# Edge MLP stage: how the first hidden tile of a pair reaches the node matmul, with the buffers and semaphores around it

A Trainium2 kernel in raw Bass, reviewed for correctness before it was run.

## The reference

~~~python
import numpy as np
import jax
import jax.numpy as jnp
def _softmax(x, axis=-1):
    return jax.nn.softmax(x, axis=axis)
def _gelu(x):
    return jax.nn.gelu(x, approximate=True)
def _silu(x):
    return jax.nn.silu(x)
def _sigmoid(x):
    return jax.nn.sigmoid(x)
def _layernorm(x, axis=-1, eps=1e-05):
    m = jnp.mean(x, axis=axis, keepdims=True)
    v = jnp.var(x, axis=axis, keepdims=True)
    return (x - m) / jnp.sqrt(v + eps)
def _scatter_add(tgt, idx, src, axis=0):
    return tgt.at[idx].add(src)
def _segment_sum(src, seg, n):
    return jax.ops.segment_sum(src, seg, n)
kernel_name = 'mk_gnn_preln_d2_gnn_r32_505172'
def setup_inputs(seed: int=0):
    np.random.seed(seed)
    _w = jnp.asarray
    def _rec_inputs():
        import jax
        import jax.numpy as jnp
        _gk = jax.random.key(seed)
        x = -0.0006008 + 1.001 * jax.random.normal(jax.random.fold_in(_gk, 1), (3125, 256), jnp.float32)
        src = jax.random.randint(jax.random.fold_in(_gk, 2), (50000,), 0, 3125, jnp.int32)
        dst = jnp.minimum((3125 * jax.random.uniform(jax.random.fold_in(_gk, 3), (50000,)) ** 2.0).astype(jnp.int32), 99999)
        _o = jnp.argsort(dst, stable=True)
        src = src[_o]
        dst = dst[_o]
        edge_attr_16 = 0.000130101 + 1.00012 * jax.random.normal(jax.random.fold_in(_gk, 12), (50000, 16), jnp.float32)
        return (x, src, dst, edge_attr_16)
    x, src, dst, edge_attr_16 = _rec_inputs()
    def _L0_gnn_setup():
        import jax, jax.numpy as jnp
        import numpy as np
        N, NODE_DIM, EDGE_DIM, HIDDEN, E = (10000, 256, 16, 512, 10000)
        key = jax.random.key(seed)
        ks = jax.random.split(key, 12)
        def lin(kw, kb, fan_in, fan_out):
            bound = 1.0 / np.sqrt(fan_in)
            W = jax.random.uniform(kw, (fan_in, fan_out), jnp.float32, -bound, bound)
            b = jax.random.uniform(kb, (fan_out,), jnp.float32, -bound, bound)
            return (W, b)
        node_features = jax.random.normal(ks[0], (N, NODE_DIM), jnp.float32)
        edge_index = jax.random.randint(ks[1], (2, E), 0, N, jnp.int32)
        edge_features = jax.random.normal(ks[2], (E, EDGE_DIM), jnp.float32)
        mW1, mb1 = lin(ks[3], ks[4], 2 * NODE_DIM + EDGE_DIM, HIDDEN)
        mW2, mb2 = lin(ks[5], ks[6], HIDDEN, NODE_DIM)
        uW1, ub1 = lin(ks[7], ks[8], 2 * NODE_DIM, HIDDEN)
        uW2, ub2 = lin(ks[9], ks[10], HIDDEN, NODE_DIM)
        return {'node_features': node_features, 'edge_index': edge_index, 'edge_features': edge_features, 'mW1': mW1, 'mb1': mb1, 'mW2': mW2, 'mb2': mb2, 'uW1': uW1, 'ub1': ub1, 'uW2': uW2, 'ub2': ub2}
    _L0_gnn_all = _L0_gnn_setup()
    _L0_gnn_in = {k: v for k, v in _L0_gnn_all.items() if k in ('mW1', 'mb1', 'mW2', 'mb2', 'uW1', 'ub1', 'uW2', 'ub2')}
    del _L0_gnn_all
    def _L1_gnn_setup():
        import jax, jax.numpy as jnp
        import numpy as np
        N, E = (50000, 25000)
        IN_C, HID_C, OUT_C = (256, 256, 256)
        def _gcn_prep(edge_index, n_nodes):
            src = jnp.concatenate([edge_index[0], jnp.arange(n_nodes, dtype=edge_index.dtype)])
            dst = jnp.concatenate([edge_index[1], jnp.arange(n_nodes, dtype=edge_index.dtype)])
            deg = jax.ops.segment_sum(jnp.ones_like(dst, dtype=jnp.float32), dst, num_segments=n_nodes)
            deg_inv_sqrt = jnp.where(deg > 0, jax.lax.rsqrt(jnp.maximum(deg, 1.0)), 0.0)
            norm = deg_inv_sqrt[src] * deg_inv_sqrt[dst]
            return (src, dst, norm)
        def _gcn_layer(x, src, dst, norm, W, b, n_nodes):
            h = x @ W
            msg = h[src] * norm[:, None]
            out = jax.ops.segment_sum(msg, dst, num_segments=n_nodes)
            return out + b
        key = jax.random.key(seed)
        ks = jax.random.split(key, 8)
        x_piece = jax.random.normal(ks[0], (N, IN_C), dtype=jnp.float32)
        edge_index_piece = jax.random.randint(ks[1], (2, E), 0, N, dtype=jnp.int64)
        batch = jnp.zeros((N,), dtype=jnp.int64)
        def glorot(k, fan_in, fan_out):
            s = jnp.sqrt(6.0 / (fan_in + fan_out)).astype(jnp.float32)
            return jax.random.uniform(k, (fan_in, fan_out), jnp.float32, -s, s)
        return {'x_piece': x_piece, 'edge_index_piece': edge_index_piece, 'batch': batch, 'W1': glorot(ks[2], IN_C, HID_C), 'b1': jnp.zeros((HID_C,), jnp.float32), 'W2': glorot(ks[3], HID_C, HID_C), 'b2': jnp.zeros((HID_C,), jnp.float32), 'W3': glorot(ks[4], HID_C, OUT_C), 'b3': jnp.zeros((OUT_C,), jnp.float32)}
    _L1_gnn_all = _L1_gnn_setup()
    _L1_gnn_in = {k: v for k, v in _L1_gnn_all.items() if k in ('W1', 'b1', 'W2', 'b2', 'W3', 'b3')}
    del _L1_gnn_all
    return {'x': x, 'src': src, 'dst': dst, 'edge_attr_16': edge_attr_16, 'L0_gnn_mW1': _L0_gnn_in['mW1'], 'L0_gnn_mb1': _L0_gnn_in['mb1'], 'L0_gnn_mW2': _L0_gnn_in['mW2'], 'L0_gnn_mb2': _L0_gnn_in['mb2'], 'L0_gnn_uW1': _L0_gnn_in['uW1'], 'L0_gnn_ub1': _L0_gnn_in['ub1'], 'L0_gnn_uW2': _L0_gnn_in['uW2'], 'L0_gnn_ub2': _L0_gnn_in['ub2'], 'L1_gnn_W1': _L1_gnn_in['W1'], 'L1_gnn_b1': _L1_gnn_in['b1'], 'L1_gnn_W2': _L1_gnn_in['W2'], 'L1_gnn_b2': _L1_gnn_in['b2'], 'L1_gnn_W3': _L1_gnn_in['W3'], 'L1_gnn_b3': _L1_gnn_in['b3']}
def reference(x, src, dst, edge_attr_16, L0_gnn_mW1, L0_gnn_mb1, L0_gnn_mW2, L0_gnn_mb2, L0_gnn_uW1, L0_gnn_ub1, L0_gnn_uW2, L0_gnn_ub2, L1_gnn_W1, L1_gnn_b1, L1_gnn_W2, L1_gnn_b2, L1_gnn_W3, L1_gnn_b3):
    import jax
    import jax.numpy as jnp
    def _L0_gnn_ref(node_features, edge_index, edge_features, mW1, mb1, mW2, mb2, uW1, ub1, uW2, ub2):
        import jax, jax.numpy as jnp
        import numpy as np
        N, NODE_DIM, EDGE_DIM, HIDDEN, E = (10000, 256, 16, 512, 10000)
        i_idx = edge_index[0]
        j_idx = edge_index[1]
        node_i = node_features[i_idx]
        node_j = node_features[j_idx]
        msg_input = jnp.concatenate([node_i, node_j, edge_features], axis=-1)
        h = jax.nn.relu(msg_input @ mW1 + mb1)
        messages = h @ mW2 + mb2
        aggregated = jax.ops.segment_sum(messages, i_idx, num_segments=node_features.shape[0])
        update_input = jnp.concatenate([node_features, aggregated], axis=-1)
        u = jax.nn.relu(update_input @ uW1 + ub1)
        updated = u @ uW2 + ub2
        return node_features + updated
    def _L1_gnn_ref(x_piece, edge_index_piece, batch, W1, b1, W2, b2, W3, b3):
        import jax, jax.numpy as jnp
        import numpy as np
        N, E = (50000, 25000)
        IN_C, HID_C, OUT_C = (256, 256, 256)
        def _gcn_prep(edge_index, n_nodes):
            src = jnp.concatenate([edge_index[0], jnp.arange(n_nodes, dtype=edge_index.dtype)])
            dst = jnp.concatenate([edge_index[1], jnp.arange(n_nodes, dtype=edge_index.dtype)])
            deg = jax.ops.segment_sum(jnp.ones_like(dst, dtype=jnp.float32), dst, num_segments=n_nodes)
            deg_inv_sqrt = jnp.where(deg > 0, jax.lax.rsqrt(jnp.maximum(deg, 1.0)), 0.0)
            norm = deg_inv_sqrt[src] * deg_inv_sqrt[dst]
            return (src, dst, norm)
        def _gcn_layer(x, src, dst, norm, W, b, n_nodes):
            h = x @ W
            msg = h[src] * norm[:, None]
            out = jax.ops.segment_sum(msg, dst, num_segments=n_nodes)
            return out + b
        n_nodes = x_piece.shape[0]
        src, dst, norm = _gcn_prep(edge_index_piece, n_nodes)
        x = _gcn_layer(x_piece, src, dst, norm, W1, b1, n_nodes)
        x = jax.nn.gelu(x)
        x = _gcn_layer(x, src, dst, norm, W2, b2, n_nodes)
        x = jax.nn.gelu(x)
        x = _gcn_layer(x, src, dst, norm, W3, b3, n_nodes)
        return x
    edge_index = jnp.stack([src, dst])
    batch0 = jnp.zeros((3125,), jnp.int32)
    h = jnp.maximum(_layernorm(x, axis=-1), 0.0)
    x = x + _L0_gnn_ref(h, edge_index, edge_attr_16, L0_gnn_mW1, L0_gnn_mb1, L0_gnn_mW2, L0_gnn_mb2, L0_gnn_uW1, L0_gnn_ub1, L0_gnn_uW2, L0_gnn_ub2)
    h = jnp.maximum(_layernorm(x, axis=-1), 0.0)
    x = x + _L1_gnn_ref(h, edge_index, batch0, L1_gnn_W1, L1_gnn_b1, L1_gnn_W2, L1_gnn_b2, L1_gnn_W3, L1_gnn_b3)
    return x
_drawn_inputs = setup_inputs
def setup_inputs(seed=0):
    import zlib
    import numpy as np
    out = dict(_drawn_inputs(seed))
    spreads = {'L1_gnn_b1': (0.0, 0.342), 'L1_gnn_b2': (0.0, 0.1), 'L1_gnn_b3': (0.0, 0.1)}
    factors = {'edge_attr_16': 3.519, 'L0_gnn_mb1': 4.29, 'L0_gnn_ub1': 8.0, 'L0_gnn_ub2': 3.463}
    for name, (base, spread) in spreads.items():
        noise = np.random.default_rng([zlib.crc32(name.encode()), seed]).standard_normal(out[name].shape)
        drawn = base * np.exp(spread * noise) if base else spread * noise
        out[name] = jnp.asarray(drawn.astype(out[name].dtype))
    for name, factor in factors.items():
        out[name] = (out[name] * factor).astype(out[name].dtype)
    return out
~~~

## The kernel before

This version passed the check below.

Parts that the change does not touch are left out, as marked.

~~~python
from contextlib import ExitStack
import concourse.bass as bass
from concourse import mybir
P = 128
ALU = mybir.AluOpType
ACT = mybir.ActivationFunctionType
AX = mybir.AxisListType
F32 = mybir.dt.float32
BF16 = mybir.dt.bfloat16
F16 = mybir.dt.float16
U16 = mybir.dt.uint16
F32R = mybir.dt.float32r
I32 = mybir.dt.int32
N = 3125
E = 50000
D = 256
HID = 512
EF = 16
NW = -(-N // P)
NPAD = NW * P
TAIL = N - (NW - 1) * P
EPS = 1e-5
CH = 7
COLS = 392
BLOCKS = COLS // CH
FULLP = E // COLS
EVENP = FULLP // 16 * 16
LASTC = E - FULLP * COLS
PADKEY = NW * P
WINS = NW + 1
CHK = 7
CW = 458
CK_MUL = 1145
CK_SHIFT = 19
BINS = WINS * CHK
BUCKETS = NW * CHK
PAIRS = E // (2 * P) + NW
NT = 2 * PAIRS
FREE = 2 * -(-E // (2 * P))
NS = -(-(-(-E // P) + NW * CHK) // 8) * 8
LT = NT + 2
BANKS = 4
HG = 5
KT = -(-NT // P)
KP = -(-PAIRS // P)
HS = NS // 2
EARLY_U = 4
FIRST_KT = -(-HS // P)
assert FIRST_KT <= KT == 4
RING = 4
LEAD = 4
SPLITS = 6
ROW = 2 + SPLITS * EF // 2
EW = SPLITS * EF
LC = 4
assert NT % LC == 0
RAWW, OUTS = 6, 4
CHUNK = 512
CHUNKS = N // CHUNK
PER = CHUNK // P
HEAVY = 4096
# ... lines 62 to 71 left out
class Names:
    def __init__(self, nc, stack):
        self.nc, self.stack = nc, stack
    def sb(self, name, shape, dt=F32):
        return self.stack.enter_context(self.nc.sbuf_tensor(name, shape, dt))
    def ps(self, name, shape, dt=F32):
        return self.stack.enter_context(self.nc.psum_tensor(name, shape, dt))
    def sem(self, name):
        return self.stack.enter_context(self.nc.semaphore(name))
# ... lines 81 to 87 left out
def sort_and_embed(nc, io, dr, keep):
    TLAG = 3
    with ExitStack() as stack:
# ... lines 91 to 96 left out
        FILL = (NT - FREE) // 2 * ROW
        EARLY = (WINS + CHK + 6) * COLS + 2 * (CH + 3) * BINS + 2 * FILL
# ... lines 99 to 116 left out
        X = early32[:, 0:(CH + 1) * BINS].rearrange("p (s w c) -> p s w c", s=CH + 1, w=WINS)
# ... lines 118 to 122 left out
        U = g.sb("U", [P, 2, CH, BINS], BF16)
# ... lines 124 to 134 left out
        G = g.sb("G", [P, WINS])
# ... lines 136 to 319 left out
        def _(pool):
            for n in range(2):
                nc.gpsimd.memset(key[n][:, :], PADKEY).then_inc(set_up, 1)
            nc.gpsimd.memset(feat[:, :, :, :], 0.0).then_inc(set_up, 1)
            nc.gpsimd.iota(iota_i[:, :], [[1, P]], base=0, channel_multiplier=0).then_inc(set_up, 1)
            nc.gpsimd.iota(part_i[:, :], [[0, 1]], base=0, channel_multiplier=1).then_inc(set_up, 1)
            nc.gpsimd.iota(bins_i[:, :], [[1, BINS]], base=0, channel_multiplier=0).then_inc(set_up, 1)
# ... lines 327 to 433 left out
        def _(dve):
# ... lines 435 to 491 left out
            HP = CHK * 2 * CH
# ... lines 493 to 548 left out
            def lower_parts(k):
                dve.wait_ge(mid2_ready, k + 1)
                f16 = ring16[:, k % RING, :, :]
                v.tensor_tensor(f16[:, :, 4 + 5 * EF:4 + 6 * EF], rest[:, k % 2, :, :],
                                f16[:, :, 4 + 3 * EF:4 + 4 * EF], ALU.subtract).then_inc(payload, 1)
            def targets_of(k):
                if k >= 2:
# ... lines 556 to 568 left out
            def layer_norm():
# ... lines 570 to 573 left out
                link(v.tensor_copy(we_part[0][:, :], we[:, :]))
                link(v.tensor_tensor(we_r[:, :], we[:, :], we_part[0][:, :], ALU.subtract))
                link(v.tensor_copy(we_part[1][:, :], we_r[:, :]))
                v.tensor_tensor(we_part[2][:, :], we_r[:, :], we_part[1][:, :], ALU.subtract).then_inc(we_parts, 1)
                dve.wait_ge(std_ready, 1)
                v.reciprocal(rstd[:, :], std[:, :]).then_inc(ln_ready, 1)
# ... lines 580 to 582 left out
            LASTB = BUCKETS - 1
            HS = NS // 2
# ... lines 585 to 596 left out
            def tables(k):
# ... lines 598 to 603 left out
                if k == 7:
# ... lines 605 to 608 left out
                    link(v.scalar_tensor_tensor(out=keep.going_on[:, 1:PAIRS], in0=block_of[:, 0:PAIRS - 1], scalar=1.0,
                                                in1=block_of[:, 1:PAIRS], op0=ALU.add, op1=ALU.subtract))
                    v.tensor_tensor(same[0:HP, :, :], G[0:HP, :].unsqueeze(2).to_broadcast([HP, WINS, CHK]),
                                    same_ck[0:HP, :].unsqueeze(1).to_broadcast([HP, WINS, CHK]), ALU.mult
# ... lines 613 to 623 left out
                if k == 11:
                    link(v.tensor_copy(n_f, last_i))
                    link(v.tensor_tensor(n_f, n_f, first_f, ALU.subtract))
                    link(v.tensor_scalar(some, tot_row, 0.0, None, ALU.is_gt))
                if k == 12:
                    link(v.scalar_tensor_tensor(out=n_f, in0=n_f, scalar=1.0, in1=some, op0=ALU.add, op1=ALU.mult))
                    link(v.tensor_tensor_scan(end_f, n_f, n_f, 0.0, ALU.add, ALU.max))
                if k == 13:
                    link(v.tensor_copy(keep.ends[:, 0:LASTB], end_f[0:1, 0:LASTB]))
                    link(v.memset(keep.ends[:, LASTB:BUCKETS], NS))
                    link(v.tensor_tensor(first_f, first_f, end_f, ALU.subtract))
                if k == 14:
                    link(v.tensor_tensor(first_f, first_f, n_f, ALU.add))
                    link(v.tensor_tensor(turn_tile[:, 0:LASTB], first_f[:, 1:BUCKETS], first_f[:, 0:LASTB],
                                         ALU.subtract))
                    link(v.tensor_tensor(turn_ck[:, 0:LASTB], ck_row[:, 1:BUCKETS], ck_row[:, 0:LASTB], ALU.subtract))
                if 15 <= k < 17:
                    column(end_f, k - 15, 0)
# ... lines 642 to 663 left out
                if 26 <= k < 28:
                    n = k - 26
                    dve.wait_ge(tables_done, 7 + n)
                    v.tensor_scalar(keep.step_at[:, n * HS:(n + 1) * HS], pH[:, 0:HS], float(CW), None, ALU.mult
                                    ).then_inc(tables_ready, 1)
                if k == 28:
# ... lines 670 to 675 left out
            for k in range(BLOCKS):
# ... lines 677 to 692 left out
                if odd == 0 and 0 <= s - 1 < NW:
                    w = s - 1
                    dve.wait_ge(a_hi, w + 1)
                    v.tensor_tensor(a_part(w, 1), pA[:, :], a_part(w, 0).bitcast(F32), ALU.subtract).then_inc(a_lo, 1)
                if odd == 0 and 0 <= s < NW:
                    dve.wait_ge(h_ready, s + 1)
# ... lines 699 to 707 left out
        def _(pe):
            mm = nc.tensor.matmul
            HP = CHK * 2 * CH
# ... lines 711 to 716 left out
            pe.wait_ge(g_ready, 1)
            mm(sum_all, ones[0:HP, :], G[0:HP, :], start=True, stop=True).then_inc(sums_done, 1)
            pe.wait_ge(x_ready, CH)
            for n in range(4):
                mm(pP[:, n * HID:n * HID + 2 * BINS], ones[0:HP, :],
                   X[0:HP, 2 * n:2 * n + 2, :, :].rearrange("p s w c -> p (s w c)"), start=True, stop=False,
                   skip_group_check=True)
            pe.wait_ge(x_ready, CH + 2)
            for n in range(4):
                m = 2 if n < 3 else 1
                last = mm(pP[:, n * HID:n * HID + m * BINS], ones[0:1, :],
                          start_x[0:1, 0:m, :, :].rearrange("p s w c -> p (s w c)"), start=False, stop=False,
                          skip_group_check=True)
            last.then_inc(first_done, 1)
            def before(k):
                pe.wait_ge(u_ready, CH * (k + 1))
                for j in range(CH):
                    last = mm(first_rows[j], before16[:, :], U[:, k % 2, j, :], start=False, stop=False,
                              skip_group_check=True)
                last.then_inc(before_done, 1)
            def move_on(k):
                pe.wait_ge(ranked, CH * (k + 1))
                for j in range(CH):
                    last = mm(first_rows[j], upto16[:, :], U[:, k % 2, j, :], start=False, stop=False,
                              skip_group_check=True)
                last.then_inc(moved_on, 1)
            LASTB = BUCKETS - 1
            HS = NS // 2
            def step_row(n, q):
                for m in range(2):
                    size = min(P, LASTB - m * P)
                    left = ones[0:size, :] if q == 0 else spread[0:size, m, q - 1, :]
                    last = mm(pH[:, 0:HS], left, ended[0:size, m, n * HS:(n + 1) * HS], start=(m == 0), stop=(m == 1))
                last.then_inc(tables_done, 1)
            def tables(k):
                if k == 6:
                    pe.wait_ge(tables_ready, 1)
                    mm(pH[:, 0:PAIRS], ones[0:NW - 1, :], ended_w, start=True, stop=True).then_inc(tables_done, 1)
                if k == 8:
                    pe.wait_ge(tables_ready, 2)
                    mm(pH[:, 0:BINS], ones[0:HP, :], same[0:HP, :, :].rearrange("p w c -> p (w c)"), start=True,
                       stop=True).then_inc(tables_done, 1)
                if 21 <= k < 27:
                    q, n = divmod(k - 21, 2)
                    pe.wait_ge(tables_ready, 3 + k - 21)
                    step_row(n, q)
            def count_targets(k):
                pe.wait_ge(oh_ready, (1 + CH) * (k + 1))
                for t in range(CH):
                    rhs = onehot_dst[:, k % 2, :, t:t + 1].rearrange("p b t -> p (b t)")
                    last = mm(in_degree, onehot_lo[:, k % 2, t, :], rhs, start=False, stop=False,
                              skip_group_check=True)
                last.then_inc(deg_done, 1)
            def known_part(w):
# ... lines 771 to 777 left out
            for k in range(BLOCKS):
# ... lines 779 to 785 left out
                if k + 1 < BLOCKS:
                    move_on(k)
                else:
                    pe.wait_ge(ranked, CH * BLOCKS)
                if k >= TLAG + 1:
# ... lines 791 to 810 left out
                if odd == 1 and 0 <= s < NW:
                    if s == 0:
                        pe.wait_ge(w_in, 48)
                    if s >= 1:
                        pe.wait_ge(a_lo, s)
                    mm(pA[:, :], ones[0:1, :], b1[0:1, :], start=True, stop=False)
                    pe.wait_ge(ht_ready, s + 1)
                    for n in range(2):
                        last = mm(pA[:, :], hT[:, s % 2, n * P:(n + 1) * P], w1[:, n, :], start=False, stop=(n == 1))
                    last.then_inc(a_done, 1)
                    known_part(s)
                tables(k)
            for k in range(BLOCKS - TLAG - 1, BLOCKS):
                count_targets(k)
def edge_mlp(nc, io, dr, keep):
    with ExitStack() as stack:
        g = Names(nc, stack)
        LCS = 4
        BR = 8
        GRP = 4
        QUADS = NT // LC
        OHQ = 4
        WHOLE, SPLIT = 3, 2
        rows = g.sb("rows", [P, LCS, LC, ROW])
        rows_i = rows[:, :, :, :].rearrange("p s t w -> p (s t w)").bitcast(I32).rearrange(
            "p (s t w) -> p s t w", s=LCS, t=LC)
        rows16 = rows[:, :, :, :].rearrange("p s t w -> p (s t w)").bitcast(BF16).rearrange(
            "p (s t w) -> p s t w", s=LCS, t=LC)
        brow = g.sb("brow", [P, BR, HID])
        oh = g.sb("oh", [P, OHQ, LC, P], F32R)
        oh_upper = oh[:, :, :, :].rearrange("p s t k -> p (s t k)").bitcast(BF16).rearrange(
            "p (s t k two) -> p s t k two", s=OHQ, t=LC, two=2)
        turned = g.sb("turned", [P, 2, 2 * P], F32R)
        turned_e = g.sb("turned_e", [EW, 2, 2 * P], BF16)
        pre = g.sb("pre", [P, 2, 2 * HID])
        whole = g.sb("hid_whole", [P, WHOLE, HID])
        upper = g.sb("hid_upper", [P, SPLIT, HID], F32R)
        lower = g.sb("hid_lower", [P, SPLIT, HID], F32R)
        ub2 = g.sb("ub2", [P, D])
        iota_i = g.sb("iota_cw_i", [P, CW], I32)
        ends_after = g.sb("ends_after", [P, NW])
        pair_m = g.sb("pair_m", [P, KP])
        col_f = brow[:, 0:2, :].rearrange("p s n -> p (s n)")[:, 0:2 * NT].rearrange("p (q t) -> p q t", q=2)
        cols_i = keep.cols[:, :, :].rearrange("p t w -> p (t w)").bitcast(I32).rearrange("p (t w) -> p t w", w=2)
        pT32 = [keep.pC[:, n * HID:(n + 1) * HID] for n in range(2)]
        pT = [t.bitcast(BF16) for t in pT32]
        pE = [keep.pC[:, 2 * HID:4 * HID], keep.pSU[:, :]]
        pN = [g.ps(f"pNode{n}", [P, HID]) for n in range(2)]
        cols_copied = g.sem("cols_copied")
        rows_in = [g.sem(f"rows_in{n}") for n in range(LCS)]
        b_in = [g.sem(f"b_in{n}") for n in range(BR)]
        oh_ready = g.sem("oh_ready2")
        turn_done = g.sem("turn_done")
        turn_copied = g.sem("turn_copied")
        edge_done = g.sem("edge_done")
        pre_ready = g.sem("pre_ready")
        whole_ready = g.sem("whole_ready")
        upper_ready = g.sem("upper_ready")
        lower_ready = g.sem("lower_ready")
        node_done = g.sem("node_done")
        sums_ready = g.sem("sums_ready")
        ub_in = g.sem("ub_in")
        ub_added = g.sem("ub_added")
        ids_ready = g.sem("ids_ready")
        col_ready = g.sem("col_ready")
        lists_done = g.sem("lists_done")
        lists_copied = g.sem("lists_copied")
        consts = g.sem("consts_e")
        chosen_ready = g.sem("chosen_ready")
        block = stack.enter_context(nc.Block(no_gpsimd_drain=True))
        @block.sync
        def _(sp):
            for m in range(QUADS):
                if m >= LCS:
                    sp.wait_ge(pre_ready, 2 * (m - LCS + 1))
                    sp.wait_ge(cols_copied, m - LCS + 1)
                sp.dma_start(rows[:, m % LCS, :, :], dr.src_list[:, m * LC:(m + 1) * LC, :]
                             ).then_inc(rows_in[m % LCS], 16)
                if m == LCS:
                    sp.dma_start(ub2[:, :], io["L0_gnn_ub2"].partition_broadcast(P)).then_inc(ub_in, 16)
            sp.wait_ge(edge_done, PAIRS)
# ... lines 892 to 897 left out
            for w in range(EARLY_U):
                sp.dma_start(keep.low[:, 2 * w:2 * w + 2, 0:D], dr.U[w, :, :].rearrange("p (b n) -> p b n", b=2)
                             ).then_inc(keep.h_in[0 if w < HG else 1], 16)
        @block.gpsimd
        def _(pool):
            nc.gpsimd.iota(iota_i[:, :], [[1, CW]], base=0, channel_multiplier=0).then_inc(ids_ready, 1)
            for t in range(NT):
                m, j = divmod(t, LC)
# ... lines 906 to 925 left out
        def _(pe):
            mm = nc.tensor.matmul
            at = blocks_of(nc, pe, keep.pair_at, 0, GRP)
            def turn(p):
# ... lines 930 to 933 left out
                for n in range(2):
                    nc.tensor.transpose(pT[p % 2][:, n * P:(n + 1) * P], oh_upper[:, q % OHQ, j + n, :, 1],
                                        keep.ident16[:, :])
                for n in range(2):
                    last = nc.tensor.transpose(pT[p % 2][0:EW, (2 + n) * P:(3 + n) * P],
                                               rows16[:, q % LCS, j + n, 4:4 + EW], keep.ident16[:, :])
                last.then_inc(turn_done, 1)
            def edge(p):
                pe.wait_ge(turn_copied, p + 1)
                if p >= 2:
                    pe.wait_ge(pre_ready, p - 1)
                for n in range(2):
                    to = pE[p % 2][:, n * HID:(n + 1) * HID]
                    mm(to, turned_e[:, p % 2, n * P:(n + 1) * P], keep.we[:, :], start=True, stop=False)
                    for k in range(2):
                        last = mm(to, turned[:, p % 2, n * P:(n + 1) * P],
                                  keep.A[:, 2 * HID + k * HID:][:, bass.ds(at[p], HID)], start=False, stop=(k == 1))
                last.then_inc(edge_done, 1)
            def node(p):
                q, j = divmod(2 * p, LC)
                if p >= 2:
                    pe.wait_ge(sums_ready, p)
                pe.wait_ge(whole_ready, p + 1)
                mm(pN[p % 2][:, :], oh[:, q % OHQ, j, :].bitcast(F32), whole[:, p % WHOLE, :], start=True, stop=False)
                pe.wait_ge(upper_ready, p + 1)
                mm(pN[p % 2][:, :], oh[:, q % OHQ, j + 1, :], upper[:, p % SPLIT, :], start=False, stop=False)
                pe.wait_ge(lower_ready, p + 1)
                mm(pN[p % 2][:, :], oh[:, q % OHQ, j + 1, :], lower[:, p % SPLIT, :], start=False, stop=True
                   ).then_inc(node_done, 1)
            def turn_degrees():
                pe.wait_ge(turn_copied, PAIRS)
                for m in range(KP):
                    size = min(P, PAIRS - m * P)
                    last = nc.tensor.transpose(pT32[0][0:size, m * P:(m + 1) * P], keep.pair_deg[:, m * P:m * P + size],
                                               keep.ident[:, :])
                last.then_inc(lists_done, 1)
            def turn_lists():
                pe.wait_ge(col_ready, 2)
                pe.wait_ge(pre_ready, PAIRS)
                for m in range(KT):
                    for q in range(2):
                        size = min(P, NT - m * P)
                        at = q * HID + m * P
                        last = nc.tensor.transpose(pE[1][0:size, at:at + P], col_f[:, q, m * P:m * P + size],
                                                   keep.ident[:, :])
                last.then_inc(lists_done, 1)
            def open_banks():
                pe.wait_ge(lists_copied, KP)
                pe.wait_ge(consts, KT + 2)
                for to in (pT32[0][:, 0:CW], pT32[1][:, 0:CW], pE[0][:, 0:CW], pE[0][:, HID:HID + CW]):
                    mm(to, keep.fresh[:, 0:P], keep.fresh[:, 0:CW], start=True, stop=True)
            def gather_first():
                pe.wait_ge(lists_copied, KP + 4)
# ... lines 987 to 1003 left out
                    turn_lists()
                if i == PAIRS + 2:
                    open_banks()
                    gather_first()
                if i % GRP == 0 and 0 < i < PAIRS:
                    at.update(blocks_of(nc, pe, keep.pair_at, i, min(GRP, PAIRS - i)))
        @block.scalar
        def _(act):
            for i in range(PAIRS + 2):
                if i < PAIRS:
                    act.wait_ge(turn_done, i + 1)
                    if i >= 2:
                        act.wait_ge(edge_done, i - 1)
                    nc.scalar.activation(turned[:, i % 2, :], pT[i % 2][:, 0:2 * P], ACT.Copy,
                                         accum_out=keep.pair_deg[:, i:i + 1])
                    nc.scalar.copy(turned_e[:, i % 2, :], pT[i % 2][0:EW, 2 * P:4 * P]).then_inc(turn_copied, 1)
                p = i - 2
                if p >= 0:
                    act.wait_ge(pre_ready, p + 1)
                    if p >= WHOLE:
                        act.wait_ge(node_done, p - WHOLE + 1)
                    nc.scalar.activation(whole[:, p % WHOLE, :], pre[:, p % 2, 0:HID], ACT.Relu
                                         ).then_inc(whole_ready, 1)
                    if p >= SPLIT:
                        act.wait_ge(node_done, p - SPLIT + 1)
                    nc.scalar.activation(upper[:, p % SPLIT, :], pre[:, p % 2, HID:2 * HID], ACT.Relu
                                         ).then_inc(upper_ready, 1)
            act.wait_ge(edge_done, PAIRS)
            act.wait_ge(lists_done, 1)
            for m in range(KP):
                size = min(P, PAIRS - m * P)
                nc.scalar.copy(keep.degT[0:size, m, :], pT32[0][0:size, m * P:(m + 1) * P]).then_inc(lists_copied, 1)
            act.wait_ge(lists_done, 2)
            full, size = KT - 1, NT - (KT - 1) * P
            for q in range(2):
                nc.scalar.copy(keep.turned_full(q),
                               pE[1][:, q * HID:q * HID + full * P].rearrange("p (m k) -> p m k", m=full)
                               ).then_inc(lists_copied, 1)
                nc.scalar.copy(keep.turned(q, full)[0:size, :], pE[1][0:size, q * HID + full * P:q * HID + KT * P]
                               ).then_inc(lists_copied, 1)
            act.wait_ge(lists_copied, KP + 4)
        @block.vector
        def _(dve):
            v = nc.vector
            v.memset(keep.sums[:, 0:HID], 0.0).then_inc(sums_ready, 1)
            at = {}
            def one_hots(q):
                dve.wait_ge(rows_in[q % LCS], 16 * (q // LCS + 1))
                if q >= OHQ:
                    dve.wait_ge(node_done, 2 * (q - OHQ) + 2)
                v.tensor_tensor(oh[:, q % OHQ, :, :], keep.iota[:, :].unsqueeze(1).to_broadcast([P, LC, P]),
                                rows[:, q % LCS, :, 0].unsqueeze(2).to_broadcast([P, LC, P]), ALU.is_equal
                                ).then_inc(oh_ready, 1)
            def add_target(p):
                dve.wait_ge(edge_done, p + 1)
                for t in (2 * p, 2 * p + 1):
                    dve.wait_ge(b_in[t % BR], 16 * (t // BR + 1))
                if p >= 2:
                    dve.wait_ge(whole_ready, p - 1)
                    dve.wait_ge(upper_ready, p - 1)
                    dve.wait_ge(lower_ready, p - 1)
                at_row = (2 * p) % BR
                v.tensor_tensor(pre[:, p % 2, :], pE[p % 2][:, :],
                                brow[:, at_row:at_row + 2, :].rearrange("p t n -> p (t n)"), ALU.add
                                ).then_inc(pre_ready, 1)
            def lower_part(p):
                dve.wait_ge(upper_ready, p + 1)
                if p >= SPLIT:
                    dve.wait_ge(node_done, p - SPLIT + 1)
                v.scalar_tensor_tensor(out=lower[:, p % SPLIT, :], in0=pre[:, p % 2, HID:2 * HID], scalar=0.0,
                                       in1=upper[:, p % SPLIT, :].bitcast(F32), op0=ALU.max, op1=ALU.subtract
                                       ).then_inc(lower_ready, 1)
            def add_pair(p):
                if p % GRP == 0:
                    first = max(p - 1, 0)
                    at.update(blocks_of(nc, dve, keep.pair_at, first, min(p + GRP, PAIRS) - first))
                dve.wait_ge(node_done, p + 1)
                dve.wait_ge(sums_ready, p + 1)
                v.scalar_tensor_tensor(out=keep.sums[:, bass.ds(at[p], HID)],
                                       in0=keep.sums[:, bass.ds(at[max(p - 1, 0)], HID)],
                                       scalar=keep.going_on[:, p:p + 1], in1=pN[p % 2][:, :],
                                       op0=ALU.mult, op1=ALU.add).then_inc(sums_ready, 1)
            def constants():
                link = keep.link
                for m in range(KT):
                    v.tensor_scalar(keep.part_m[:, m:m + 1], keep.part[:, :], float(m * P), None, ALU.add
                                    ).then_inc(consts, 1)
                link(v.memset(keep.fresh[:, :], 0.0))
                v.tensor_copy(keep.fresh[:, CW:CW + P], keep.ident16[:, :]).then_inc(consts, 1)
                for m in range(KP):
                    link(v.tensor_scalar(pair_m[:, m:m + 1], keep.part[:, :], float(m * P), 2.0, ALU.add, ALU.mult))
                    link(v.tensor_scalar(ends_after[:, :], keep.tiles_end[:, 0:NW], pair_m[:, m:m + 1], None,
                                         ALU.is_gt))
                    link(v.tensor_copy(keep.pair_w[:, m, 0:1], ends_after[:, 0:1]))
                    link(v.tensor_tensor(keep.pair_w[:, m, 1:NW], ends_after[:, 1:NW], ends_after[:, 0:NW - 1],
                                         ALU.subtract))
                dve.wait_ge(ids_ready, 1)
                v.tensor_copy(keep.iota_cw[:, :], iota_i[:, :]).then_inc(consts, 1)
            def choose(m):
                v.tensor_scalar(keep.chosen(m, 0), keep.step_tile[:, 0:HS], keep.part_m[:, m:m + 1], None,
                                ALU.is_equal).then_inc(chosen_ready, 1)
            one_hots(0)
            for i in range(PAIRS + 5):
                if i % 2 == 0 and i // 2 + 1 < QUADS:
                    one_hots(i // 2 + 1)
                if 0 <= i - 1 < PAIRS:
                    add_target(i - 1)
                if 0 <= i - 2 < PAIRS:
                    lower_part(i - 2)
                if 0 <= i - 4 < PAIRS:
                    add_pair(i - 4)
                if i == 0:
                    constants()
                if i == PAIRS + 1:
                    dve.wait_ge(consts, KT + 2)
                    for m in range(FIRST_KT):
                        choose(m)
            dve.wait_ge(chosen_ready, FIRST_KT)
            dve.wait_ge(sums_ready, PAIRS + 1)
def build_and_update(nc, io, dr, keep):
    with ExitStack() as stack:
        g = Names(nc, stack)
        SLOTS = 8
        GRP = 4
        AHEAD = 5
        UNITS = 9
        TURNS = NW + 2
        SHARE = 4
        turned, fresh, iota_cw, pair_w, degT = keep.turned, keep.fresh, keep.iota_cw, keep.pair_w, keep.degT
        keep.raw_at = nc.sbuf_base
        keep.raw0 = g.sb("raw_first", [P, RAWW, CHUNK], U16)
        rows = g.sb("c_rows", [P, OUTS, CW], U16)
        src_s = g.sb("src_s", [P, NS])
        dst_s = g.sb("dst_s", [P, NS])
        src_oh = g.sb("src_oh", [P, SLOTS, P], BF16)
        dst_oh = g.sb("dst_oh", [P, SLOTS, CW], BF16)
        mb2 = g.sb("mb2", [P, 2])
        degs = g.sb("degs", [P, 2, P])
# ... lines 1142 to 1186 left out
        def with_loops(b):
            at = min(max(CW + (b % CHK) * CW - (b // CHK) * P, 0), CW + P)
            return fresh[:, at:at + CW]
        block = stack.enter_context(nc.Block(no_gpsimd_drain=True))
        @block.gpsimd
        def _(pool):
# ... lines 1193 to 1203 left out
        def _(dve):
            v = nc.vector
            link = keep.link
            v.tensor_tensor(dst_s[:, 0:HS], pU[:, 0:HS], keep.step_at[:, 0:HS], ALU.subtract).then_inc(steps_ready, 1)
            dve.wait_ge(steps_ready, 2)
            def one_hots(s):
# ... lines 1210 to 1217 left out
            for i in range(TURNS):
                for u in range(UNITS):
                    upto = min(NS, first_step(i, u) + AHEAD)
                    for s in range(made, upto):
                        one_hots(s)
                    made = max(made, upto)
                    if u == 0 and i < NW:
                        dve.wait_ge(st_done, i + 1)
# ... lines 1226 to 1236 left out
                    if u == 8 and i == 0:
                        dve.wait_ge(gathered, 3)
                        v.tensor_copy(src_s[:, HS:NS], pU[:, 0:HS]).then_inc(steps_ready, 1)
                        v.tensor_tensor(dst_s[:, HS:NS], pX[:, HID - HS:HID], keep.step_at[:, HS:NS], ALU.subtract
                                        ).then_inc(steps_ready, 1)
                        dve.wait_ge(steps_ready, 4)
# ... lines 1243 to 1257 left out
                    if u == 8 and 0 <= i - 1 < NW:
                        w = i - 1
                        dve.wait_ge(u_done, w + 1)
                        if w >= 1:
                            dve.wait_ge(x_done, w)
                        dve.wait_ge(h_in[0 if w < HG else 1], 16 * (HG if w < HG else NW - HG))
                        link(v.tensor_tensor(uT.rearrange("p (b n) -> p b n", b=2),
                                             pU[:, :].rearrange("p (b n) -> p b n", b=2), known_u(w), ALU.add))
                        v.tensor_scalar(uT, uT, 0.0, None, ALU.max).then_inc(u_ready, 1)
                    if u == 8 and i < NW:
                        dve.wait_ge(agg_done, i + 1)
                        if i >= 1:
                            dve.wait_ge(u_done, i)
                        else:
                            dve.wait_ge(w_in, 16 * 6)
                        if i % 2 == 0:
# ... lines 1274 to 1286 left out
        def _(sp):
# ... lines 1288 to 1291 left out
            for s0 in range(0, NS, GRP):
# ... lines 1293 to 1297 left out
                if later < NW:
                    if later == 8:
                        sp.wait_ge(gathered, 3)
                    sp.dma_start(known_u(later), dr.U[later, :, :].rearrange("p (b n) -> p b n", b=2)
                                 ).then_inc(h_in[0 if later < HG else 1], 16)
                    later += 1
            last = (RAWW - 1) * CHK + (CHUNK - 1) // CW
            for n in range(OUTS):
                sp.wait_ge(c_out[n], 16 * len(range(n, last + 1, OUTS)))
# ... lines 1307 to 1309 left out
        def _(pe):
# ... lines 1311 to 1317 left out
            def gather_second(q):
                if q == 0:
                    pe.wait_ge(chosen_ready, KT)
                for m in range(KT):
                    size = min(P, NT - m * P)
                    last = mm(pU[:, 0:HS] if q == 0 else pX[:, HID - HS:HID], turned(q, m)[0:size, :],
                              keep.chosen(m, 1)[0:size, :], start=(m == 0), stop=(m == KT - 1))
                last.then_inc(gathered, 1)
            at = {}
            def build_step(s):
# ... lines 1328 to 1333 left out
                if s % SHARE:
                    pe.wait_ge(src_ready, s - s // SHARE)
                else:
                    pe.wait_ge(src_own, s // SHARE + 1)
                pe.wait_ge(dst_ready, s + 1)
                mm(pC[:, bass.ds(at[s % GRP], CW)], src_oh[:, s % SLOTS, :], dst_oh[:, s % SLOTS, :], start=False,
                   stop=False, skip_group_check=True).then_inc(step_done, 1)
            def message(i, half):
                if half == 0:
                    pe.wait_ge(st_ready, i + 1)
                    if i >= 1:
                        pe.wait_ge(at_ready, 2 * i)
                    else:
                        pe.wait_ge(w_in, 16 * 6)
                    if i % 2 == 0:
# ... lines 1349 to 1358 left out
            def hidden(w, m):
                if m == 0:
                    pe.wait_ge(at_ready, 2 * w + 2)
                    if w >= 1:
                        pe.wait_ge(u_ready, w)
                    else:
                        pe.wait_ge(steps_ready, 4)
                for k in range(2):
# ... lines 1367 to 1401 left out
        def _(act):
            nc.scalar.copy(src_s[:, 0:HS], pS[:, 0:HS]).then_inc(steps_ready, 1)
            for b in range(BANKS):
                nc.scalar.copy(bank[b][:, 0:CW], with_loops(b)).then_inc(zeroed, 1)
            out = dr.C.rearrange("(p w) n -> p w n", w=NW)
            for b in range(BUCKETS):
# ... lines 1408 to 1414 left out
                if b >= OUTS:
                    act.wait_ge(c_out[b % OUTS], 16 * (b // OUTS))
                nc.scalar.copy(rows[:, b % OUTS, :], bank[b % BANKS][:, 0:CW]).then_inc(copied, 1)
                act.wait_ge(copied, b + 1)
                if b + BANKS < BUCKETS:
                    nc.scalar.copy(bank[b % BANKS][:, 0:CW], with_loops(b + BANKS)).then_inc(zeroed, 1)
                act.dma_start(out[:, w, c * CW:(c + 1) * CW], rows[:, b % OUTS, :]).then_inc(c_out[b % OUTS], 16)
def graph_layers(nc, io, dr, keep, out):
    with ExitStack() as stack:
        g = Names(nc, stack)
        L, RAWS, FS = 3, 4, 6
        LASTW = NW - 1
        GROUPS = LASTW // RAWW
        PARTS = 5
        PART = N // PARTS
        ORDER = [*range(2 * PER), LASTW, *range(2 * PER, LASTW)]
        raw = g.sb("raw", [P, RAWS - 1, RAWW, CHUNK], U16)
        raw_tail = g.sb("raw_tail", [P, LASTW, TAIL], U16)
        F = g.sb("F", [P, FS, CHUNK], F32R)
# ... lines 1434 to 1734 left out
        def _(pe):
            mm = nc.tensor.matmul
            def heavy_ranks():
                pe.wait_ge(heavy_ready, 1)
                mm(pO[1][0][:, 0:NW], keep.before_m[:, :], heavy[:, :], start=True, stop=True)
                mm(pO[1][0][:, 32:32 + NW], keep.ones[:, :], heavy[:, :], start=True, stop=True).then_inc(picks_done, 1)
            def heavy_ids():
                for win in range(NW):
# ... lines 1743 to 1781 left out
            def tail(k):
                mm(pP[0:TAIL, :], F_last[:, CHUNKS * CHUNK:N], y[:, LASTW, :, :].rearrange("p k n -> p (k n)"),
                   start=False, stop=True, skip_group_check=True).then_inc(tail_done, 1)
            def turn_tail(k):
                pe.wait_ge(sum_ready, k + 1)
# ... lines 1787 to 1838 left out
def build(nc, io, out):
    dr, keep = Store(), Store()
    with ExitStack() as stack:
# ... lines 1842 to 1845 left out
        dr.src_list = nc.dram_tensor("src_list", [P, LT, ROW], F32).ap()
        dr.U = nc.dram_tensor("U_parts", [NW, P, HID], F32).ap()
        dr.B = nc.dram_tensor("B_rows", [NPAD, HID], F32).ap()
        dr.C = nc.dram_tensor("C_rows", [P * NW, CHK * CW], U16).ap()
# ... lines 1850 to 1906 left out
_INS = ["x", "src", "dst", "edge_attr_16", "L0_gnn_mW1", "L0_gnn_mb1", "L0_gnn_mW2", "L0_gnn_mb2", "L0_gnn_uW1",
        "L0_gnn_ub1", "L0_gnn_uW2", "L0_gnn_ub2", "L1_gnn_W1", "L1_gnn_b1", "L1_gnn_W2", "L1_gnn_b2", "L1_gnn_W3",
        "L1_gnn_b3"]
def kernel(**inputs):
# ... lines 1911 to 1916 left out
    for name in _INS:
        a = _np.ascontiguousarray(inputs[name])
        arrays[f"in_{name}_dram"] = a
        io[name] = nc.dram_tensor(f"in_{name}_dram", a.shape, _mybir.dt.from_np(a.dtype), kind="ExternalInput").ap()
    out = nc.dram_tensor("out_0_dram", (N, D), _mybir.dt.float32, kind="ExternalOutput").ap()
# ... lines 1922 to 1925 left out
~~~

## The change

In every fourth pair of edge tiles, the node sum's first tile no longer goes through one fp32 matmul. It is split into an upper and a lower float32r part and takes two float32r matmuls, as the second tile already does. The other pairs keep the fp32 path, so the work is balanced between TensorE on one side and ScalarE and VectorE on the other. To pay for the two new buffers, `whole` drops to two slots and the int32 iota scratch moves into a part of `pre` that is not yet in use.

~~~diff
--- before.py
+++ after.py
@@ -829,9 +829,10 @@
         BR = 8
         GRP = 4
         QUADS = NT // LC
         OHQ = 4
-        WHOLE, SPLIT = 3, 2
+        WHOLE, SPLIT = 2, 2
+        BOTH = 4
         rows = g.sb("rows", [P, LCS, LC, ROW])
         rows_i = rows[:, :, :, :].rearrange("p s t w -> p (s t w)").bitcast(I32).rearrange(
             "p (s t w) -> p s t w", s=LCS, t=LC)
         rows16 = rows[:, :, :, :].rearrange("p s t w -> p (s t w)").bitcast(BF16).rearrange(
@@ -845,10 +846,12 @@
         pre = g.sb("pre", [P, 2, 2 * HID])
         whole = g.sb("hid_whole", [P, WHOLE, HID])
         upper = g.sb("hid_upper", [P, SPLIT, HID], F32R)
         lower = g.sb("hid_lower", [P, SPLIT, HID], F32R)
+        upper_a = g.sb("hid_upper_a", [P, HID], F32R)
+        lower_a = g.sb("hid_lower_a", [P, HID], F32R)
         ub2 = g.sb("ub2", [P, D])
-        iota_i = g.sb("iota_cw_i", [P, CW], I32)
+        iota_i = pre[:, 1, 0:CW].bitcast(I32)
         ends_after = g.sb("ends_after", [P, NW])
         pair_m = g.sb("pair_m", [P, KP])
         col_f = brow[:, 0:2, :].rearrange("p s n -> p (s n)")[:, 0:2 * NT].rearrange("p (q t) -> p q t", q=2)
         cols_i = keep.cols[:, :, :].rearrange("p t w -> p (t w)").bitcast(I32).rearrange("p (t w) -> p t w", w=2)
@@ -866,8 +869,10 @@
         pre_ready = g.sem("pre_ready")
         whole_ready = g.sem("whole_ready")
         upper_ready = g.sem("upper_ready")
         lower_ready = g.sem("lower_ready")
+        upper_a_ready = g.sem("upper_a_ready")
+        lower_a_ready = g.sem("lower_a_ready")
         node_done = g.sem("node_done")
         sums_ready = g.sem("sums_ready")
         ub_in = g.sem("ub_in")
         ub_added = g.sem("ub_added")
@@ -952,10 +957,17 @@
             def node(p):
                 q, j = divmod(2 * p, LC)
                 if p >= 2:
                     pe.wait_ge(sums_ready, p)
-                pe.wait_ge(whole_ready, p + 1)
-                mm(pN[p % 2][:, :], oh[:, q % OHQ, j, :].bitcast(F32), whole[:, p % WHOLE, :], start=True, stop=False)
+                if p % BOTH == BOTH - 1:
+                    pe.wait_ge(upper_a_ready, p // BOTH + 1)
+                    mm(pN[p % 2][:, :], oh[:, q % OHQ, j, :], upper_a[:, :], start=True, stop=False)
+                    pe.wait_ge(lower_a_ready, p // BOTH + 1)
+                    mm(pN[p % 2][:, :], oh[:, q % OHQ, j, :], lower_a[:, :], start=False, stop=False)
+                else:
+                    pe.wait_ge(whole_ready, p - p // BOTH + 1)
+                    mm(pN[p % 2][:, :], oh[:, q % OHQ, j, :].bitcast(F32), whole[:, p % WHOLE, :],
+                       start=True, stop=False)
                 pe.wait_ge(upper_ready, p + 1)
                 mm(pN[p % 2][:, :], oh[:, q % OHQ, j + 1, :], upper[:, p % SPLIT, :], start=False, stop=False)
                 pe.wait_ge(lower_ready, p + 1)
                 mm(pN[p % 2][:, :], oh[:, q % OHQ, j + 1, :], lower[:, p % SPLIT, :], start=False, stop=True
@@ -1021,10 +1033,13 @@
                 if p >= 0:
                     act.wait_ge(pre_ready, p + 1)
                     if p >= WHOLE:
                         act.wait_ge(node_done, p - WHOLE + 1)
-                    nc.scalar.activation(whole[:, p % WHOLE, :], pre[:, p % 2, 0:HID], ACT.Relu
-                                         ).then_inc(whole_ready, 1)
+                    if p % BOTH == BOTH - 1:
+                        nc.scalar.activation(upper_a[:, :], pre[:, p % 2, 0:HID], ACT.Relu).then_inc(upper_a_ready, 1)
+                    else:
+                        nc.scalar.activation(whole[:, p % WHOLE, :], pre[:, p % 2, 0:HID], ACT.Relu
+                                             ).then_inc(whole_ready, 1)
                     if p >= SPLIT:
                         act.wait_ge(node_done, p - SPLIT + 1)
                     nc.scalar.activation(upper[:, p % SPLIT, :], pre[:, p % 2, HID:2 * HID], ACT.Relu
                                          ).then_inc(upper_ready, 1)
@@ -1058,9 +1073,9 @@
                 dve.wait_ge(edge_done, p + 1)
                 for t in (2 * p, 2 * p + 1):
                     dve.wait_ge(b_in[t % BR], 16 * (t // BR + 1))
                 if p >= 2:
-                    dve.wait_ge(whole_ready, p - 1)
+                    dve.wait_ge(whole_ready, p - 1 - (p - 1) // BOTH)
                     dve.wait_ge(upper_ready, p - 1)
                     dve.wait_ge(lower_ready, p - 1)
                 at_row = (2 * p) % BR
                 v.tensor_tensor(pre[:, p % 2, :], pE[p % 2][:, :],
@@ -1072,8 +1087,15 @@
                     dve.wait_ge(node_done, p - SPLIT + 1)
                 v.scalar_tensor_tensor(out=lower[:, p % SPLIT, :], in0=pre[:, p % 2, HID:2 * HID], scalar=0.0,
                                        in1=upper[:, p % SPLIT, :].bitcast(F32), op0=ALU.max, op1=ALU.subtract
                                        ).then_inc(lower_ready, 1)
+            def lower_part_a(p):
+                dve.wait_ge(upper_a_ready, p // BOTH + 1)
+                if p >= BOTH:
+                    dve.wait_ge(node_done, p - BOTH + 1)
+                v.scalar_tensor_tensor(out=lower_a[:, :], in0=pre[:, p % 2, 0:HID], scalar=0.0,
+                                       in1=upper_a[:, :].bitcast(F32), op0=ALU.max, op1=ALU.subtract
+                                       ).then_inc(lower_a_ready, 1)
             def add_pair(p):
                 if p % GRP == 0:
                     first = max(p - 1, 0)
                     at.update(blocks_of(nc, dve, keep.pair_at, first, min(p + GRP, PAIRS) - first))
@@ -1108,8 +1130,10 @@
                     one_hots(i // 2 + 1)
                 if 0 <= i - 1 < PAIRS:
                     add_target(i - 1)
                 if 0 <= i - 2 < PAIRS:
+                    if (i - 2) % BOTH == BOTH - 1:
+                        lower_part_a(i - 2)
                     lower_part(i - 2)
                 if 0 <= i - 4 < PAIRS:
                     add_pair(i - 4)
                 if i == 0:
~~~

## The check

The check is the build for the chip, then a run in the instruction-level simulator with its race detector on. The run must end, and the outputs must be finite and agree with the reference within bounds. The ways it can end:

A. it passes
B. a data race: two accesses to the same memory (SBUF, PSUM or DRAM) that nothing orders, a PSUM bank conflict among them
C. a semaphore race: a wait that different increments can meet, or an increment or clear that is not ordered with a wait and can change what the wait sees
D. deadlock or hang: instructions wait on each other for ever, whether the build finds the cycle, the simulator stops, or the run times out
E. NaN or inf turns up in an output or on the way
F. wrong values: finite, but they differ from the reference by more than the check allows
G. a read of memory that was never written or still holds another tile's data, or an access out of bounds
H. the build refuses the kernel: no space, an operand or instruction that the hardware rules do not allow, or a check of the builder such as low-precision accumulation
I. the chip stops the program with an error

## The review, before the run

Constants: `PAIRS` = 195 + 25 = 220, `BOTH` = 4, `WHOLE` = `SPLIT` = 2. Pairs 3, 7, … 219 take the new path, which gives 55 split pairs and 165 whole pairs.

**Counts.**
- After pair p, `whole_ready` equals p+1 − (p+1)//4. Where p%4 ≠ 3 this is `p - p // BOTH + 1`, which is what `node` waits for.
- `add_target(p)` needs pairs 0..p−2 and waits for `p - 1 - (p - 1) // BOTH`. For p=4 that is 3 (pairs 0, 1, 2), for p=5 it is 3 (pair 3 skipped), and for p=6 it is 4. All are right.
- `upper_a_ready` and `lower_a_ready` each rise once per split pair, and `p // BOTH + 1` gives 1 at p=3 and 55 at p=219. Each has one incrementing engine.
- No visible wait still expects 220 on `whole_ready`.

**`whole`, two slots.** ScalarE waits for `node_done` ≥ p−1 before writing, so node(p−2) is finished. Slot 0 goes 0, 2, 4, 6 and slot 1 goes 1, 5, 9. The previous reader is always at p−2 or earlier.

**`upper_a`, one slot.** It is rewritten at p after node(p−2). Node(p−4) had waited for `lower_a_ready`, so both the PE reads and VectorE's read in `lower_part_a(p-4)` are over.

**`lower_a`, one slot.** It is guarded by `dve.wait_ge(node_done, p - BOTH + 1)`, which means node(p−4), its only earlier reader.

**`pre` against the new readers.**
- `lower_part_a(p)` reads `pre` after `upper_a_ready`, and ScalarE raised that after `pre_ready` ≥ p+1.
- Before `add_target(p+2)` overwrites the slot, `upper_ready` and `lower_ready` are waited for. Both come from later instructions on the same engines as the `_a` readers. The kernel already relies on such order where `turned` is covered by the `turn_copied` increment on `turned_e`.

**Deadlock.**
- ScalarE's first activation now waits for node(p−2) instead of node(p−3). The following `upper` activation already waited for node(p−2), so the wait only moves one activation earlier in the trip.
- Node(p−2) needs add_pair(p−4) and lower_part(p−2). Both sit in VectorE trip p, before trip p+2, where `lower_part_a(p)` runs.
- `lower_part_a` comes before `lower_part`, and PE consumes them in that order.

**Numerics and operand rules.** Both operands of the new matmuls are F32R, as in the second tile's pair. The residual is max(pre,0) − upper, the expression already accepted. `start=True` is on the first matmul and `stop=True` on the last. The PSUM wait on `sums_ready` is unchanged.

**Space.** Two 2048-byte buffers are added. One 2048-byte slot and 458·4 = 1832 bytes are removed, for a net +216 bytes per partition. The hidden `keep` allocations prevent an exact total.

**Least trusted: `iota_i = pre[:, 1, 0:CW].bitcast(I32)`.**
- GpSimd writes it first, and `constants()` waits for `ids_ready` at i=0 before copying it to `iota_cw`. The first overwrite is `add_target(1)` at i=2.
- ScalarE reads that slot only after `pre_ready` ≥ 2. The GpSimd write is ordered before VectorE's overwrite through `ids_ready`.
- The copy's read and the later overwrite are both on VectorE, and no wait on `consts` stands between them. `add_target` waits on its own earlier reads only from p=2.
- `edge_done` ≥ 2 does not appear to add an order, since the one-hots it needs were issued before `constants()`.
- What remains is VectorE's in-order queue, with `add_target(0)` and `one_hots(2)` in between. The Trainium skill's VectorE page warns that a same-engine read after write can be stale. This is the opposite direction: an earlier read finishes streaming before a later instruction writes.
- A strict detector could still object, and elsewhere the kernel does wait on its own engine in such cases (`lower_ready` in `add_target`, `copied` before a bank is refilled).

Chances: A 0.69, B 0.14, C 0.01, D 0.03, E 0.01, F 0.03, G 0.02, H 0.06, I 0.01.

Forecast: A

## The result

The version failed with a data race.

~~~text
RaceCondition: Single-core race (core 0)
WRITE(pre) without proper synchronization with prior op READ(pre) which is DVE instruction #2354, but this WRITE is only synchronized with DVE instructions through #2353.
Prior Instruction I-19386 : DVE TensorCopy wait:S[ids_ready]>=1 out=[dt.float16@iota_cw_set:[[458, 128], [1, 458]]] in=[dt.int32@pre_set+1024:[[2048, 128], [1, 458]]]  update:S[consts_e]++1
Current Instruction I-19396 : DVE TensorTensor wait:S[b_in3]>=16 out=[dt.float32@pre_set+1024:[[2048, 128], [1, 1024]]] in=[dt.float32@pSU_set:[[1024, 128], [1, 1024]], dt.float32@brow_set+1024:[[4096, 128], [1, 1024]]] op=AluOpType.add  update:S[pre_ready]++1
~~~

## The repair

A later version passed the same check. Against the failing version:

~~~diff
--- before.py
+++ after.py
@@ -1067,18 +1067,20 @@
                 if q >= OHQ:
                     dve.wait_ge(node_done, 2 * (q - OHQ) + 2)
                 v.tensor_tensor(oh[:, q % OHQ, :, :], keep.iota[:, :].unsqueeze(1).to_broadcast([P, LC, P]),
                                 rows[:, q % LCS, :, 0].unsqueeze(2).to_broadcast([P, LC, P]), ALU.is_equal
                                 ).then_inc(oh_ready, 1)
             def add_target(p):
                 dve.wait_ge(edge_done, p + 1)
                 for t in (2 * p, 2 * p + 1):
                     dve.wait_ge(b_in[t % BR], 16 * (t // BR + 1))
+                if p == 1:
+                    dve.wait_ge(consts, KT + 2)
                 if p >= 2:
                     dve.wait_ge(whole_ready, p - 1 - (p - 1) // BOTH)
                     dve.wait_ge(upper_ready, p - 1)
                     dve.wait_ge(lower_ready, p - 1)
                 at_row = (2 * p) % BR
                 v.tensor_tensor(pre[:, p % 2, :], pE[p % 2][:, :],
                                 brow[:, at_row:at_row + 2, :].rearrange("p t n -> p (t n)"), ALU.add
                                 ).then_inc(pre_ready, 1)
             def lower_part(p):
~~~

## Why

**What the change introduced.** Before the change, the iota scratch was its own buffer: `iota_i = g.sb("iota_cw_i", [P, CW], I32)`. Nothing in the code shown wrote over it later, so the copy out of it needed no one to wait for it. The change makes it a view: `iota_i = pre[:, 1, 0:CW].bitcast(I32)`. Slot 1 of `pre` now has a reader that the waits on `pre` do not know about.

**The reader.** It is the last line of `constants()`: `v.tensor_copy(keep.iota_cw[:, :], iota_i[:, :]).then_inc(consts, 1)`. `constants()` runs once, at i = 0. The message's prior instruction matches it:
- It waits for `ids_ready` ≥ 1 and increments `consts`.
- It reads int32 from `pre_set+1024`, 458 elements per partition, which is `CW`, and writes `iota_cw`.

**The writer.** It is `add_target(1)`, called at i = 2:
- Its output is 1024 elements at `pre_set+1024`, which is slot 1 whole.
- Its PSUM operand is `pSU`, which is `pE[1]`.
- `at_row` = (2·1) % 8 = 2, and 2·512 = 1024, the printed `brow` offset.
- For t = 3 the wait is `b_in[3]` ≥ 16·(3 // 8 + 1) = 16, as printed. Pair 5 has the same rows and slot but needs 32, so this is pair 1.

**Why nothing orders them.** In code order VectorE issues the copy, `add_target(0)`, `one_hots(2)`, then `add_target(1)`. The copy announces its end only through `consts`. In the code shown, `consts` is next waited for at i = PAIRS + 1 on VectorE and in `open_banks` on TensorE, more than 200 trips later.

`add_target(1)` waits for `edge_done` ≥ 2 and for `b_in[2]` and `b_in[3]`. Its waits on earlier readers of `pre` stand under `if p >= 2:`. They skip p = 1 because in the old layout the first write of slot 1 had no earlier reader.

The detector does not take VectorE's program order as proof that an earlier instruction has finished. It found the write ordered after VectorE instruction #2353 and the copy is #2354, so one instruction is missing. The instruction issued just before the copy is a `link(...)` call. It is plausibly #2353 and waited for inside `link`, whose definition is among the lines left out.

**The repair.** It adds `if p == 1:` with `dve.wait_ge(consts, KT + 2)` to `add_target`. `consts` gets KT = 4 increments from the `part_m` loop, one from the copy into `fresh` and one from the iota copy. That is 6 = KT + 2, so the wait cannot pass before the iota copy has completed.

This is a cure: the write now waits for the reader's own completion. It cannot deadlock, because all six increments belong to VectorE instructions at i = 0, ahead of the wait at i = 2. The copy's own wait is on `ids_ready`, which the first GpSimd instruction of the stage raises unconditionally.

One wait at p = 1 is enough. In the code shown the iota view is read once, and later writes of slot 1 follow `add_target(1)`.

The repair touches nothing else. The two-slot `whole`, the single-slot `upper_a` and `lower_a`, the changed `whole_ready` counts and the extra float32r matmuls all stayed as they were and passed. They have no part in the failure.

**Not settled.** Giving `iota_i` its own buffer again would also remove the alias, but whether the space allows it cannot be counted from the code shown (not run).

## On a chip

Harm on a chip looks unlikely: the copy's read would have to be overtaken by a write three instructions later on the same engine, and the Trainium skill's page "VectorE: DVE Perf Modes" describes a next instruction as waiting for the pipeline to empty unless it is not held. That page measures stale reads after a write, not a write that overtakes an earlier read, and nothing was run on a chip, so this rests on the code order and an inference.

## The review in hindsight

The review found the exact spot, named it the least trusted and stated the missing order: "no wait on `consts` stands between them". It named the cause but forecast A, with 0.14 on B.

The step that went wrong is "This is the opposite direction: an earlier read finishes streaming before a later instruction writes." That argues about what silicon would do, while the check includes a race detector. The review allowed that "A strict detector could still object", but its forecast leaned on the detector crediting VectorE's queue order for a write after a read.

The code spoke against this in the same function. `dve.wait_ge(lower_ready, p - 1)` is VectorE waiting on its own `lower_part(p-2)`, which reads the very slot about to be overwritten. That is the same hazard on the same engine and buffer, and it is guarded. The review cited that wait and then treated it as a sign of strictness rather than as the rule.

Its remaining checks held. The counts, the two-slot `whole`, the `_a` buffers and the deadlock argument went unchanged into the version that passed.

## What to carry to other kernels

When a scratch buffer becomes a view of a working buffer, list every reader of the scratch and find the wait that makes the buffer's first real write follow each one. Guards written as `if p >= 2:` assume that the first use of each slot has no earlier reader, and an alias breaks that assumption. Here the check did not count program order on VectorE as order between a read and a later write. Look for a wait on a semaphore that is raised once the reader has completed.
